# Banded attention with sinks, then a top-2 mixture-of-experts layer

A Trainium2 kernel in raw Bass, and a series of changes to it. Each change is traced through the code, then its result is given.

The kernel normalises the rows of four batches, projects them to queries, keys and values, and runs banded attention with sinks over 32 groups of 16 units each. As a batch's attention ends, a routing stage normalises the result, takes a softmax over 8 experts, picks two per row, counts positions, and scatters rows into expert slots in DRAM. Eight experts then run over their slots, and each row gathers and adds its two weighted results. Each engine has its own program, written with explicit semaphores and buffers. On VectorE the routing stage is `dve_route`, whose helper `step` raises `s_route` by one and then waits for a numbered value counted from 14 increments per batch.

## The kernel

This version passes the check below. Parts that the changes do not touch are left out, as marked.

~~~python
from contextlib import ExitStack
import concourse.bass as bass
from concourse import mybir
from concourse.alu_op_type import AluOpType as ALU
F32 = mybir.dt.float32
F32R = mybir.dt.float32r
U32 = mybir.dt.uint32
ACT = mybir.ActivationFunctionType
AX = mybir.AxisListType.X
P = 128
B, L, D = 4, 512, 256
T = B * L
TILES = T // P
TPB = L // P
KC = D // P
NKV, QM, HD = 8, 4, 64
NQ = NKV * QM
GROUPS = B * NKV
BAND = 64
GW = QM * HD + 2 * HD
RH = HD // 4
PAIRS = QM // 2
UNITS = QM * TPB
E, HID, CAP, TOPK = 8, 1024, 640, 2
HC = HID // P
SLOTT = CAP // P
HALF = CAP // 2
EPS = 1e-5
SCALE = HD ** -0.5
MASKED = -3.0e38
NOWHERE = 1.0e6
LAG = 4
CHUNK, RING5 = 2, 4
RING = 8
def moe_layer(nc, x, w_qkv, w_out, sink, gate_w, w1, b1, w2, b2, rope, out):
    ctx = ExitStack()
    with ctx:
        slot_rows = nc.dram_tensor("slot_rows", (E * CAP, D), F32, kind="Internal").ap()
        x_parts = nc.dram_tensor("x_parts", (B, P, 2 * KC * L), F32, kind="Internal").ap()
        expert_rows = nc.dram_tensor("expert_rows", (E * CAP, D), F32, kind="Internal").ap()
        def sem(name):
            return ctx.enter_context(nc.semaphore(name))
        def sb(name, shape, dt=F32, c=ctx):
            return c.enter_context(nc.sbuf_tensor(name, shape, dt))
        banks = [ctx.enter_context(nc.psum_tensor(f"bank{i}", [P, 512], F32)) for i in range(8)]
        FFN2 = banks[3:8]
        SCORE, TURN = banks[0:2], banks[2:4]
        OUT, PROJ, QTURN, KTURN = banks[4], banks[5], banks[6], banks[7]
        LN_TILES = TILES - TPB
        x_sb = sb("x_sb", [P, TILES, D])
        identity = sb("identity", [P, P])
        stats = sb("stats", [P, LN_TILES, 6])
        mean_var = sb("mean_var", [P, LN_TILES, 2])
        var_eps = sb("var_eps", [P, LN_TILES])
        std = sb("std", [P, LN_TILES])
        rstd0 = sb("rstd0", [P, LN_TILES])
        newton = sb("newton", [P, LN_TILES])
        rstd = sb("rstd", [P, LN_TILES])
        gate_sb = sb("gate_sb", [P, KC, E])
        xn2 = sb("xn2", [P, TPB, D])
        x2T = sb("x2T", [P, TPB * KC, P])
        before = sb("before", [P, P])
        ones = sb("ones", [P, P])
        iota8 = sb("iota8", [P, E])
        logit_max = sb("logit_max", [P, TPB])
        gates = sb("gates", [P, TPB, E])
# ... lines 67 to 79 left out
        slot_f = sb("slot_f", [P, TPB, TOPK])
        skip_f = sb("skip_f", [P, TPB, TOPK])
        scatter_idx = sb("scatter_idx", [P, TPB * TOPK], U32)
        gather_idx = sb("gather_idx", [P, TILES * TOPK], U32)
        item_w = sb("item_w", [P, TILES * TOPK])
        s_const = sem("s_const")
        s_x_in = [sem(f"s_x_in{b}") for b in range(B)]
        s_w0_in = sem("s_w0_in")
        s_wo_in = sem("s_wo_in")
        s_sink_in = sem("s_sink_in")
        s_weights_in = sem("s_weights_in")
        s_weights2_in = sem("s_weights2_in")
        s_small_in = sem("s_small_in")
        s_gate_in = sem("s_gate_in")
        s_bias_in = sem("s_bias_in")
        s_rows_gone = sem("s_rows_gone")
        s_pool = sem("s_pool")
        s_hi = sem("s_hi")
        s_pool2 = sem("s_pool2")
        s_ln = sem("s_ln")
        s_sink = sem("s_sink")
        s_denom = sem("s_denom")
        s_place = sem("s_place")
        s_route = sem("s_route")
        s_top = sem("s_top")
        s_first = sem("s_first")
        s_passed = sem("s_passed")
        s_var = sem("s_var")
        s_std = sem("s_std")
        s_norm = sem("s_norm")
        s_norm_turned = sem("s_norm_turned")
        s_xT_hi = sem("s_xT_hi")
        s_xT_lo = sem("s_xT_lo")
        s_parts_out = sem("s_parts_out")
        s_wq_hi = sem("s_wq_hi")
        s_wq_lo = sem("s_wq_lo")
        s_xcur = sem("s_xcur")
        s_batch = sem("s_batch")
        s_proj = sem("s_proj")
        s_proj_out = sem("s_proj_out")
        s_v = sem("s_v")
# ... lines 121 to 124 left out
        s_scores = sem("s_scores")
        s_neg_max = sem("s_neg_max")
        s_probs = sem("s_probs")
        s_turned = sem("s_turned")
# ... lines 129 to 177 left out
        MASK_W = 2 * L - P
# ... lines 179 to 227 left out
        AHEAD = {
# ... lines 229 to 232 left out
        def start_ahead(eng, name):
            for s in AHEAD[name]:
                eng.sem_inc(s, 1)
        def later(n):
            return not isinstance(n, int) or n > 0
        def plain(eng):
            eng.sem_inc(s_passed, 1)
        x_rows = x.rearrange("b (t p) d -> p (b t) d", p=P)
        out_rows = out.rearrange("b (t p) d -> p (b t) d", p=P)
        PROJ_AT = {-15: 0, -13: 1, -11: 2, -7: 3}
        QK_AT = {-11: 0, -8: 1, -5: 2, -2: 3}
        PV_AT = {13 + 8 * p + c: (p, c) for p in range(PAIRS) for c in range(TPB)}
        SINK_AT = {8: 0, 16: 1}
        RECIP_AT = {11: 0, 17: 1}
        WIDEN_AT = {13: 0, 19: 1}
        HEADS_AT = {17: 0, 25: 1}
        Y_AT = {27: 0, 29: 1}
        def period(step, g, j, prev=True, cur=True, nxt=True, also=None, b=None):
            for n in range(UNITS):
                if cur:
                    step(n, g, j, int(nxt), b)
                if prev:
                    step(n + UNITS, g - 1, 1 - j, int(cur) + int(nxt), b)
                if nxt:
                    step(n - UNITS, g + 1, 1 - j, 2, b)
                if also:
                    also(n)
        ROUTE_FROM = -4
        TURN2_AT = {3: 0, 6: 1}
        LOGITS_AT = 7
        COUNT_AT = 12
        def all_periods(eng, step, route):
            def route_first(b):
                return lambda n: route(n - UNITS, b, False) if n - UNITS >= ROUTE_FROM else None
# ... lines 267 to 282 left out
        def xT_part(n, part):
            b, t = divmod(n, TPB)
            if b == 0:
                return xcur[:, part, :, t * P:(t + 1) * P]
            return probs_t[b][:, part * KC:(part + 1) * KC, t * P:(t + 1) * P].bitcast(F32R)
        NORM_BANKS = banks[0:4]
        WQ_RAW = [(first, buf.rearrange("p h q -> p (h q)")[:, 0:KC * n * GW]
                   .rearrange("p (c s n) -> p c s n", c=KC, n=GW), n)
                  for first, buf, n in [(0, heads_sb[:, :, :], 1), (1, probs_ring[:, :, :], 5), (6, probs_t[0][:, :, :], 2)]]
        def wq_raw(a, b):
            for first, view, n in WQ_RAW:
                if first <= a and b <= first + n:
                    return view[:, :, a - first:b - first, :]
        block = ctx.enter_context(nc.Block())
        @block.sync
        def _(sp):
            sp.dma_start(x_sb[:, 0:TPB, :], x_rows[:, 0:TPB, :]).then_inc(s_x_in[0], 16)
            QW, KW = NQ * HD, NKV * HD
            parts = [(0, QM * HD, 0), (QM * HD, HD, QW), (QM * HD + HD, HD, QW + KW)]
            def load_wq(first, n, done):
                for kc in range(KC):
                    rows = w_qkv[kc * P:(kc + 1) * P, :]
                    for at, width, col in parts:
                        a = col + first * width
                        sp.dma_start(wq_raw(first, first + n)[:, kc, :, at:at + width],
                                     rows[:, a:a + n * width].rearrange("p (g n) -> p g n", n=width)).then_inc(done, 16)
# ... lines 309 to 320 left out
            for b in range(1, B):
                sp.wait_ge(s_xT_hi, (b + 1) * TPB)
                sp.wait_ge(s_xT_lo, (b + 1) * TPB)
                sp.dma_start(x_parts[b], probs_t[b][:, :, :].rearrange("p c q -> p (c q)")).then_inc(s_parts_out, 16)
            sp.wait_ge(s_const, 3)
            sp.dma_start(slot_rows.rearrange("(p j) d -> p j d", p=P),
                         x2T[:, 0:KC, :].rearrange("p c d -> p (c d)").unsqueeze(1)
                         .broadcast_to([P, E * CAP // P, D])).then_inc(s_zero_rows, 16)
            sp.wait_ge(s_proj, GROUPS * TPB)
            sp.dma_start(w1_raw[:, :, :], w1[0].rearrange("(c p) n -> p c n", p=P)).then_inc(s_w1_in, 16)
# ... lines 331 to 333 left out
            sp.dma_start(b2_sb[:, :, :].rearrange("p e d -> p (e d)"),
                         b2.rearrange("(a e) d -> a (e d)", a=1).partition_broadcast(P)
                         .rearrange("p a n -> p (a n)")).then_inc(s_bias_in, 16)
            sp.wait_ge(s_scattered, 16 * TILES * TOPK)
            def slots_in(e):
                sp.dma_start(slots[:, :, :], slot_rows[bass.ds(e * CAP, CAP), :]
                             .rearrange("(p j) d -> p j d", j=SLOTT)).then_inc(s_slots_in, 16)
            def rows_out(e):
                sp.wait_ge(s_expert_sb, SLOTT * e + SLOTT)
                sp.dma_start(expert_rows[bass.ds(e * CAP, CAP), :].rearrange("(p j) d -> p j d", j=SLOTT),
                             expert_sb[:, :, :]).then_inc(s_expert_out, 16)
# ... lines 345 to 369 left out
        def _(pool):
            start_ahead(pool, "pool")
            steps = [0]
            def own(ins):
                steps[0] += 1
                ins.then_inc(s_pool, 1)
                pool.wait_ge(s_pool, steps[0])
            own(nc.gpsimd.memset(identity[:, :], 0.0))
            nc.gpsimd.affine_select(out=identity[:, :], in_=identity[:, :], compare_op=ALU.not_equal, fill=1.0,
                                    base=0, pattern=[[-1, P]], channel_multiplier=1).then_inc(s_const, 1)
            pool.wait_ge(s_const, 1)
            nc.gpsimd.tensor_copy(identity_r[:, :], identity[:, :]).then_inc(s_const, 1)
            nc.gpsimd.memset(x2T[:, 0:KC, :], 0.0)
            own(nc.gpsimd.memset(mask[:, :], MASKED))
            own(nc.gpsimd.affine_select(out=mask[:, :], in_=mask[:, :], compare_op=ALU.is_ge, fill=0.0,
                                        base=L - P, pattern=[[-1, MASK_W]], channel_multiplier=1))
            nc.gpsimd.affine_select(out=mask[:, :], in_=mask[:, :], compare_op=ALU.is_ge, fill=0.0,
                                    base=BAND - 1 - (L - P), pattern=[[1, MASK_W]],
                                    channel_multiplier=-1).then_inc(s_const, 1)
            before_group = steps[0]
            ROT_STEPS = 4
            def split(g, t):
# ... lines 392 to 396 left out
                NH = QM + 1
# ... lines 398 to 403 left out
                base = before_group + q * ROT_STEPS
                nc.gpsimd.tensor_tensor(a, rot, cos.broadcast_to([P, NH, 2, RH]), ALU.mult).then_inc(s_pool, 1)
                nc.gpsimd.tensor_tensor(c[:, :, 0, :], rot[:, :, 1, :], sin.broadcast_to([P, NH, RH]),
                                        ALU.mult).then_inc(s_pool, 1)
                nc.gpsimd.tensor_tensor(c[:, :, 1, :], rot[:, :, 0, :], nsin.broadcast_to([P, NH, RH]),
                                        ALU.mult).then_inc(s_pool, 1)
                pool.wait_ge(s_pool, base + 3)
                nc.gpsimd.tensor_tensor(rot, a, c, ALU.add).then_inc(s_pool, 1)
                pool.wait_ge(s_pool, base + 4)
                plain(pool)
# ... lines 414 to 423 left out
            def keep_v(g, j):
                if later(2 * g - 2):
                    pool.wait_ge(s_pv, 2 * g - 2 + 1)
                plain(pool)
                nc.gpsimd.tensor_copy(v_sb[j][:, :, :], v_next[:, :, :]).then_inc(s_v, 1)
            pool.wait_ge(s_small_in, 16)
            def group(g, j, routed=None):
                for t in range(TPB):
                    split(g, t)
                keep_v(g, j)
                if routed is not None:
                    for t in range(TPB):
                        scatter(routed, t)
            def scatter(b, t):
                if t == 0:
                    pool.wait_ge(s_routed, b + 1)
                plain(pool)
                for k in range(TOPK):
                    c = t * TOPK + k
                    nc.gpsimd.indirect_dma_start(
                        slot_rows, bass.IndirectOffsetOnAxis(ap=scatter_idx[:, c:c + 1], axis=0),
                        xn2[:, t, :], None, bounds_check=E * CAP - 1, oob_is_err=False).then_inc(s_scattered, 16)
            group(0, 0)
            nc.gpsimd.memset(ones[:, :], 1.0)
# ... lines 448 to 451 left out
            nc.gpsimd.affine_select(out=before[:, :], in_=before[:, :], compare_op=ALU.is_gt, fill=0.0, base=0,
                                    pattern=[[1, P]], channel_multiplier=-1).then_inc(s_const, 1)
            for g in range(1, 4):
                group(g, g % 2)
            pool.wait_ge(s_parts_out, 16 * (B - 1))
            pool.wait_ge(s_zero_rows, 16)
            with pool.Fori(0, B - 1) as b:
# ... lines 459 to 469 left out
                group(b * NKV + (NKV + 3), 1, routed=b)
                pool.wait_ge(s_scattered, b * (16 * TPB * TOPK) + 16 * TPB * TOPK)
                pool.sem_inc(s_rows_gone, 1)
            with pool.Fori(0, NKV // 2 - 2) as i:
# ... lines 474 to 496 left out
        def _(act):
            def root(n):
                act.wait_ge(s_var, n + 1)
                nc.scalar.activation(std[:, 0:(TPB, LN_TILES)[n]], var_eps[:, 0:(TPB, LN_TILES)[n]],
                                     ACT.Sqrt).then_inc(s_std, 1)
            def norm_hi(n):
                act.wait_ge(s_norm_turned, n + 1)
                nc.scalar.activation(xT_part(n, 0), NORM_BANKS[n % 4][:, 0:D].rearrange("p (c q) -> p c q", c=KC),
                                     ACT.Copy).then_inc(s_xT_hi, 1)
            def wq_hi(a, b):
                nc.scalar.activation(w_qkv_hi[:, :, a:b, :], wq_raw(a, b), ACT.Copy).then_inc(s_wq_hi, 1)
            def proj_out(g, t):
                q = g * TPB + t
                act.wait_ge(s_proj, q + 1)
                if later(q - 1):
                    act.wait_ge(s_split, q - 1)
                if t == 0 and later(g):
                    act.wait_ge(s_v, g)
                nc.scalar.activation(qk_sb[t % 2][:, :], PROJ[:, 0:GW - HD], ACT.Copy)
                nc.scalar.activation(v_next[:, t, :], PROJ[:, GW - HD:GW], ACT.Copy).then_inc(s_proj_out, 1)
            def k_out(g, j, t):
                act.wait_ge(s_qk_turned, g * TPB + t + 1)
                nc.scalar.activation(k_st[j][:, :, t * P:(t + 1) * P],
                                     KTURN[:, 0:2 * P].rearrange("p (s q) -> p s q", s=2),
                                     ACT.Copy).then_inc(s_k_ready, 1)
            def act_step(n, g, j, follow, routed):
# ... lines 523 to 532 left out
                if 0 <= n < UNITS:
                    act.wait_ge(s_neg_max, g * UNITS + n + 1)
                    nc.scalar.activation(probs[n % RING][:, :], probs[n % RING][:, :], ACT.Exp,
                                         bias=neg_max[j][:, n:n + 1], scale=-1.0,
                                         accum_out=sums[j][:, n:n + 1]).then_inc(s_probs, 1)
                u = n - LAG
                if 0 <= u < UNITS and u % 2 == 1:
                    h, t = divmod(u, TPB)
                    act.wait_ge(s_turned, g * UNITS + u + 1)
# ... lines 542 to 544 left out
                        act.wait_ge(s_parts_out, 16 * (B - 1))
                    nc.scalar.activation(probs_t[h][:, :, t * P:(t + 1) * P],
                                         TURN[1][:, :].rearrange("p (c q) -> p c q", c=TPB),
                                         ACT.Copy).then_inc(s_probs_t[1], 1)
                if n in SINK_AT:
                    p = SINK_AT[n]
                    act.wait_ge(s_sink_arg, 2 * g + p + 1)
                    nc.scalar.activation(sink_exp[:, 8 * p:8 * p + 8], sink_arg[:, 8 * p:8 * p + 8],
                                         ACT.Exp).then_inc(s_sink_exp, 1)
            act.wait_ge(s_w0_in, 16 * 3 * KC)
            wq_hi(0, 1)
            root(0)
            for n in range(TPB):
                norm_hi(n)
            proj_out(0, 0)
            proj_out(0, 1)
            root(1)
            proj_out(0, 2)
            k_out(0, 0, 0)
            act.wait_ge(s_weights_in, 16 * 3 * KC)
            wq_hi(1, 2)
            for n in range(TPB, 2 * TPB):
                norm_hi(n)
            wq_hi(2, 6)
            proj_out(0, 3)
            k_out(0, 0, 1)
            for n in range(2 * TPB, 3 * TPB):
                norm_hi(n)
            act.wait_ge(s_weights2_in, 16 * 3 * KC)
            wq_hi(6, 8)
            k_out(0, 0, 2)
            for n in range(3 * TPB, 4 * TPB):
                norm_hi(n)
            k_out(0, 0, 3)
            def act_route(r, b, last):
                if r == 0:
                    act.wait_ge(s_var, b + 3)
                    nc.scalar.activation(std[:, 0:TPB], var_eps[:, 0:TPB], ACT.Sqrt).then_inc(s_std, 1)
                if r == min(TURN2_AT):
                    act.wait_ge(s_zero_rows, 16)
                if r in TURN2_AT:
                    half = TURN2_AT[r]
                    act.wait_ge(s_norm2_turned, b * 2 + half + 1)
                    nc.scalar.activation(x2T[:, half * 4:half * 4 + 4, :],
                                         KTURN[:, :].rearrange("p (c q) -> p c q", c=4),
                                         ACT.Copy).then_inc(s_x2T, 1)
                if r == LOGITS_AT + 1:
                    act.wait_ge(s_shifted, b + 1)
                    nc.scalar.activation(gates[:, :, :], gates[:, :, :], ACT.Exp).then_inc(s_gate_exp, 1)
            all_periods(act, act_step, act_route)
            act.wait_ge(s_residual, 2 * GROUPS + 1)
# ... lines 596 to 599 left out
            def w1_split(e):
                act.wait_ge(s_w1_in, e * 16 + 16)
                if later(e):
                    act.wait_ge(s_hidden, e * HC)
                nc.scalar.activation(w1_hi[:, :, :], w1_raw[:, :, :], ACT.Copy).then_inc(s_w1_hi, 1)
                if later(e):
                    act.wait_ge(s_relu, e * HC)
                nc.scalar.activation(b1_cur[:, :], b1_sb[:, bass.ds(e, 1), :].rearrange("p a c -> p (a c)"),
                                     ACT.Copy).then_inc(s_b1, 1)
            def w2_split(e):
                act.wait_ge(s_w2_in, e * 16 + 16)
                if later(e):
                    act.wait_ge(s_expert, e * SLOTT)
                nc.scalar.activation(w2_hi[:, :, :], w2_raw[:, :, :], ACT.Copy).then_inc(s_w2_hi, 1)
            def slots_split(e):
                for c in range(3):
                    act.wait_ge(s_slots_turned, e * 3 + (c + 1))
                    n0, n1 = c * 512, min(KC * CAP, c * 512 + 512)
                    nc.scalar.activation(slots_hi[:, n0:n1], banks[c][:, 0:n1 - n0],
                                         ACT.Copy).then_inc(s_slots_hi, 1)
# ... lines 620 to 642 left out
        def _(dve):
            start_ahead(dve, "dve")
            LN_STEPS = [0, 2 * TPB + 5, 2 * TPB + 5 + 2 * LN_TILES + 5]
            def layernorm(n, first, tiles):
                k = LN_STEPS[n] + 2 * tiles
                for t in range(tiles):
                    if t % TPB == 0:
                        dve.wait_ge(s_x_in[(first + t) // TPB], 16)
                    nc.vector.bn_stats(stats[:, t, :], x_sb[:, first + t, :]).then_inc(s_ln, 1)
                    dve.wait_ge(s_ln, LN_STEPS[n] + 2 * t + 1)
                    nc.vector.bn_aggr(mean_var[:, t, :], stats[:, t, :]).then_inc(s_ln, 1)
                dve.wait_ge(s_ln, k)
                nc.vector.tensor_scalar(var_eps[:, 0:tiles], mean_var[:, 0:tiles, 1], EPS, None, ALU.add).then_inc(s_var, 1)
                dve.wait_ge(s_std, n + 1)
                nc.vector.reciprocal(rstd0[:, 0:tiles], std[:, 0:tiles]).then_inc(s_ln, 1)
                dve.wait_ge(s_ln, k + 1)
                nc.vector.tensor_tensor(newton[:, 0:tiles], rstd0[:, 0:tiles], rstd0[:, 0:tiles], ALU.mult).then_inc(s_ln, 1)
                dve.wait_ge(s_ln, k + 2)
                nc.vector.tensor_tensor(newton[:, 0:tiles], newton[:, 0:tiles], var_eps[:, 0:tiles],
                                        ALU.mult).then_inc(s_ln, 1)
                dve.wait_ge(s_ln, k + 3)
                nc.vector.tensor_scalar(newton[:, 0:tiles], newton[:, 0:tiles], -0.5, 1.5,
                                        ALU.mult, ALU.add).then_inc(s_ln, 1)
                dve.wait_ge(s_ln, k + 4)
                nc.vector.tensor_tensor(rstd[:, 0:tiles], rstd0[:, 0:tiles], newton[:, 0:tiles], ALU.mult).then_inc(s_ln, 1)
                dve.wait_ge(s_ln, k + 5)
            def normalise(n, t):
                if n >= TPB:
                    dve.wait_ge(s_norm_turned, n - TPB + 1)
                nc.vector.tensor_scalar(xn2[:, n % TPB, :], x_sb[:, n, :], mean_var[:, t, 0:1],
                                        rstd[:, t:t + 1], ALU.subtract, ALU.mult).then_inc(s_norm, 1)
            def norm_lo(n):
                dve.wait_ge(s_xT_hi, n + 1)
                nc.vector.tensor_tensor(xT_part(n, 1), NORM_BANKS[n % 4][:, 0:D].rearrange("p (c q) -> p c q", c=KC),
                                        xT_part(n, 0).bitcast(F32), ALU.subtract).then_inc(s_xT_lo, 1)
            def wq_lo(a, b, n):
                dve.wait_ge(s_wq_hi, n)
                nc.vector.tensor_tensor(w_qkv_lo[:, :, a:b, :], wq_raw(a, b), w_qkv_hi[:, :, a:b, :].bitcast(F32),
                                        ALU.subtract).then_inc(s_wq_lo, 1)
            def q_out(g, j, t):
                dve.wait_ge(s_qk_turned, g * TPB + t + 1)
                nc.vector.tensor_copy(q_st[j][:, :, t * P:(t + 1) * P],
                                      QTURN[:, :].rearrange("p (h q) -> p h q", h=QM)).then_inc(s_q_ready, 1)
            def sinks(g, j):
                cols = sink_all[:, bass.ds((g % NKV) * QM, QM)]
                nc.vector.tensor_copy(sink_cur[:, j, :], cols).then_inc(s_sink, 1)
                nc.vector.tensor_scalar(sink_neg[:, j, :], cols, -1.0, None, ALU.mult).then_inc(s_sink, 1)
            def dve_step(n, g, j, follow, routed):
                if n == -1:
                    sinks(g, j)
                if 0 <= n < UNITS:
                    U = g * UNITS + n
                    h, t = divmod(n, TPB)
                    dve.wait_ge(s_scores, U + 1)
                    if n == 0:
                        dve.wait_ge(s_sink, 2 * g + 2)
                    if later(U - RING + 1):
                        dve.wait_ge(s_turned, U - RING + 1)
                    plain(dve)
                    nc.vector.tensor_tensor_reduce(
                        probs[n % RING][:, :], SCORE[n % 2][:, :], mask[:, L - P - t * P:2 * L - P - t * P], -SCALE,
                        sink_neg[:, j, h:h + 1], ALU.add, ALU.min, neg_max[j][:, n:n + 1]).then_inc(s_neg_max, 1)
                u = n - LAG
                if 0 <= u < UNITS and u % 2 == 0:
                    h, t = divmod(u, TPB)
                    dve.wait_ge(s_turned, g * UNITS + u + 1)
                    if later(2 * g - 1 + h // 2):
                        dve.wait_ge(s_pv, 2 * g - 1 + h // 2 + 1)
                    elif u < 2:
                        dve.wait_ge(s_parts_out, 16 * (B - 1))
                    nc.vector.tensor_copy(probs_t[h][:, :, t * P:(t + 1) * P],
                                          TURN[0][:, :].rearrange("p (c q) -> p c q", c=TPB)
                                          ).then_inc(s_probs_t[0], 1)
                if n in SINK_AT:
                    p = SINK_AT[n]
                    dve.wait_ge(s_neg_max, g * UNITS + 8 * p + 8)
                    nc.vector.tensor_tensor(
                        sink_arg[:, 8 * p:8 * p + 8].rearrange("p (h t) -> p h t", t=TPB),
                        neg_max[j][:, 8 * p:8 * p + 8].rearrange("p (h t) -> p h t", t=TPB),
                        sink_cur[:, j, 2 * p:2 * p + 2].unsqueeze(2).broadcast_to([P, 2, TPB]),
                        ALU.add).then_inc(s_sink_arg, 1)
                if n in RECIP_AT:
                    p = RECIP_AT[n]
                    dve.wait_ge(s_probs, g * UNITS + 8 * p + 8)
                    dve.wait_ge(s_sink_exp, 2 * g + p + 1)
                    nc.vector.tensor_tensor(denom[:, 8 * p:8 * p + 8], sums[j][:, 8 * p:8 * p + 8],
                                            sink_exp[:, 8 * p:8 * p + 8], ALU.add).then_inc(s_denom, 1)
                    dve.wait_ge(s_denom, 4 * g + 2 * p + 1)
                    nc.vector.reciprocal(recip[:, 8 * p:8 * p + 8], denom[:, 8 * p:8 * p + 8]).then_inc(s_denom, 1)
                    dve.wait_ge(s_denom, 4 * g + 2 * p + 2)
                    if later(2 * g + p):
                        dve.wait_ge(s_recip_wide, 2 * g + p)
                    nc.vector.tensor_copy(recip_cols[:, :, :, :],
                                          recip[:, 8 * p:8 * p + 8].rearrange("p (h t) -> p t h", t=TPB)
                                          .unsqueeze(3).broadcast_to([P, TPB, 2, HD])).then_inc(s_recip, 1)
                if n in HEADS_AT:
                    p = HEADS_AT[n]
                    dve.wait_ge(s_pv, 2 * g + p + 1 + 1)
                    dve.wait_ge(s_recip_sb, 2 * g + p + 1)
                    if later(2 * g):
                        dve.wait_ge(s_y, 2 * g + 1)
                    nc.vector.tensor_tensor(heads[p][:, :], OUT[:, :], recip_sb[:, :], ALU.mult).then_inc(s_heads, 1)
                if n - 1 in Y_AT:
                    half = Y_AT[n - 1]
# ... lines 747 to 750 left out
                    nc.vector.tensor_tensor(rows, rows, PROJ[:, :].rearrange("p (t d) -> p t d", t=2),
                                            ALU.add).then_inc(s_residual, 1)
                if n in QK_AT:
                    q_out(g, j, QK_AT[n])
            nc.vector.memset(placed[:, :], 0.0).then_inc(s_place, 1)
            layernorm(0, 0, TPB)
            for n in range(TPB):
# ... lines 758 to 770 left out
                for n in range(b * TPB, b * TPB + TPB):
                    norm_lo(n)
            q_out(0, 0, 3)
            dve.wait_ge(s_sink_in, 16)
            sinks(0, 0)
            wq_lo(6, 8, 4)
            def dve_route(r, b, last):
                def step(ins, n):
                    ins.then_inc(s_route, 1)
                    dve.wait_ge(s_route, b * 14 + n)
                def ln(ins, n):
                    ins.then_inc(s_ln, 1)
                    dve.wait_ge(s_ln, b * 13 + (LN_STEPS[2] + n))
                if r < 0:
                    t = r - ROUTE_FROM
                    dve.wait_ge(s_residual, b * (2 * NKV) + (2 * NKV + t // 2))
                    plain(dve)
                    ln(nc.vector.bn_stats(stats[:, t, :], x_sb[:, bass.ds(b * TPB + t, 1), :]
                                          .rearrange("p a d -> p (a d)")), 2 * t + 1)
                    plain(dve)
                    nc.vector.bn_aggr(mean_var[:, t, :], stats[:, t, :]).then_inc(s_ln, 1)
                if r == 0:
                    dve.wait_ge(s_ln, b * 13 + (LN_STEPS[2] + 8))
                    nc.vector.tensor_scalar(var_eps[:, 0:TPB], mean_var[:, 0:TPB, 1], EPS, None, ALU.add).then_inc(s_var, 1)
                if r == 1:
                    dve.wait_ge(s_std, b + 3)
# ... lines 797 to 803 left out
                if r in (2, 3):
                    for t in (2 * r - 4, 2 * r - 3):
                        nc.vector.tensor_scalar(xn2[:, t, :],
                                                x_sb[:, bass.ds(b * TPB + t, 1), :].rearrange("p a d -> p (a d)"),
                                                mean_var[:, t, 0:1], rstd[:, t:t + 1],
                                                ALU.subtract, ALU.mult).then_inc(s_norm2, 1)
                if r == LOGITS_AT + 1:
                    dve.wait_ge(s_logits, b + 1)
                    logits = PROJ[:, 0:TPB * E].rearrange("p (t e) -> p t e", e=E)
                    step(nc.vector.tensor_reduce(logit_max[:, :], logits, AX, ALU.max), 1)
                    nc.vector.tensor_tensor(gates[:, :, :], logits,
                                            logit_max[:, :].unsqueeze(2).broadcast_to([P, TPB, E]),
                                            ALU.subtract).then_inc(s_shifted, 1)
                if r == LOGITS_AT + 2:
                    dve.wait_ge(s_gate_exp, b + 1)
                    step(nc.vector.tensor_reduce(gate_sum[:, :], gates[:, :, :], AX, ALU.add), 2)
                    step(nc.vector.reciprocal(gate_sum[:, :], gate_sum[:, :]), 3)
                    step(nc.vector.tensor_tensor(gates[:, :, :], gates[:, :, :],
                                                 gate_sum[:, :].unsqueeze(2).broadcast_to([P, TPB, E]), ALU.mult), 4)
                    plain(dve)
                    for t in range(TPB):
                        nc.vector.max(top_val[:, t, :], gates[:, t, :]).then_inc(s_top, 1)
                if r == LOGITS_AT + 3:
                    dve.wait_ge(s_top, b * (2 * TPB) + TPB)
                    plain(dve)
                    for t in range(TPB):
                        nc.vector.max_index(top_idx[:, t, :], top_val[:, t, :], gates[:, t, :]).then_inc(s_top, 1)
                    dve.wait_ge(s_top, b * (2 * TPB) + 2 * TPB)
                    step(nc.vector.tensor_copy(top_e[:, :, :], top_idx[:, :, 0:TOPK]), 5)
                if r == COUNT_AT - 1:
                    for c in range(TOPK):
                        ins = nc.vector.tensor_tensor(onehot[:, :, c, :],
                                                      iota8[:, :].unsqueeze(1).broadcast_to([P, TPB, E]),
                                                      top_e[:, :, c].unsqueeze(2).broadcast_to([P, TPB, E]), ALU.is_equal)
                    step(ins, 6)
                    nc.vector.tensor_tensor(count[:, :, :], onehot[:, :, 0, :], onehot[:, :, 1, :],
                                            ALU.add).then_inc(s_count, 1)
                if r == COUNT_AT:
                    step(nc.vector.tensor_tensor(top_sum[:, :], top_val[:, :, 0], top_val[:, :, 1], ALU.add), 7)
                    step(nc.vector.tensor_scalar(top_sum[:, :], top_sum[:, :], 1e-8, None, ALU.add), 8)
                    step(nc.vector.reciprocal(top_sum[:, :], top_sum[:, :]), 9)
                    nc.vector.tensor_tensor(top_w[:, :, :], top_val[:, :, 0:TOPK],
                                            top_sum[:, :].unsqueeze(2).broadcast_to([P, TPB, TOPK]), ALU.mult)
                if r == COUNT_AT + 1:
                    dve.wait_ge(s_prefix, b + 1)
                    dve.wait_ge(s_place, b + 1)
                    counts = KTURN[:, 0:(TPB + 1) * E].rearrange("p (t e) -> p t e", e=E)
                    step(nc.vector.tensor_tensor(prefix[:, :, :], counts[:, 0:TPB, :],
                                                 placed[:, :].unsqueeze(1).broadcast_to([P, TPB, E]), ALU.add), 10)
                    nc.vector.tensor_tensor(placed[:, :], placed[:, :], counts[:, TPB, :], ALU.add).then_inc(s_place, 1)
                if r == COUNT_AT + 1:
                    step(nc.vector.tensor_tensor(picked[:, :, :, :], onehot[:, :, :, :],
                                                 prefix[:, :, :].unsqueeze(2).broadcast_to([P, TPB, TOPK, E]),
                                                 ALU.mult), 11)
                    step(nc.vector.tensor_reduce(position[:, :, :], picked[:, :, :, :], AX, ALU.add), 12)
                if r == 14:
                    nc.vector.tensor_scalar(valid[:, :, :], position[:, :, :], float(CAP), None, ALU.is_lt)
                    nc.vector.tensor_scalar(slot_f[:, :, :], top_e[:, :, :], float(CAP), None, ALU.mult)
                    step(nc.vector.tensor_scalar(position[:, :, :], position[:, :, :], float(CAP - 1), None, ALU.min), 13)
                if r == 15:
                    nc.vector.tensor_tensor(item_w[:, bass.ds(b * (TPB * TOPK), TPB * TOPK)]
                                            .rearrange("p (t c) -> p t c", c=TOPK),
                                            top_w[:, :, :], valid[:, :, :], ALU.mult)
                    nc.vector.tensor_scalar(skip_f[:, :, :], valid[:, :, :], -NOWHERE, NOWHERE, ALU.mult, ALU.add)
                    step(nc.vector.tensor_tensor(slot_f[:, :, :], slot_f[:, :, :], position[:, :, :], ALU.add), 14)
                    nc.vector.tensor_copy(gather_idx[:, bass.ds(b * (TPB * TOPK), TPB * TOPK)]
                                          .rearrange("p (t c) -> p t c", c=TOPK), slot_f[:, :, :])
                    nc.vector.tensor_tensor(scatter_idx[:, :].rearrange("p (t c) -> p t c", c=TOPK), slot_f[:, :, :],
                                            skip_f[:, :, :], ALU.add).then_inc(s_routed, 1)
            dve.wait_ge(s_const, 4)
            all_periods(dve, dve_step, dve_route)
            def slots_split(e):
                for c in range(3):
                    n0, n1 = c * 512, min(KC * CAP, c * 512 + 512)
                    dve.wait_ge(s_slots_hi, e * 3 + (c + 1))
                    nc.vector.tensor_tensor(slots_lo[:, n0:n1], banks[c][:, 0:n1 - n0],
                                            slots_hi[:, n0:n1].bitcast(F32), ALU.subtract).then_inc(s_slots_lo, 1)
            def hidden_split(e):
                if later(e):
                    dve.wait_ge(s_expert, e * SLOTT)
                for c in range(HC):
                    n = e * HC + c
                    dve.wait_ge(s_relu, n + 1)
                    nc.vector.tensor_copy(hidden_hi[:, c, :], hidden[c % 2][:, :]).then_inc(s_hidden_hi, 1)
                    dve.wait_ge(s_hidden_hi, n + 1)
                    nc.vector.tensor_tensor(hidden_lo[:, c, :], hidden[c % 2][:, :],
                                            hidden_hi[:, c, :].bitcast(F32), ALU.subtract).then_inc(s_hidden_lo, 1)
            def rows_out(e):
                if later(e):
                    dve.wait_ge(s_expert_out, e * 16)
                for s in range(SLOTT):
                    dve.wait_ge(s_expert, e * SLOTT + (s + 1))
                    nc.vector.tensor_tensor(expert_sb[:, s, :], FFN2[s][:, 0:D],
                                            b2_sb[:, bass.ds(e, 1), :].rearrange("p a d -> p (a d)"),
                                            ALU.add).then_inc(s_expert_sb, 1)
            slots_split(0)
            hidden_split(0)
# ... lines 901 to 908 left out
            for q in range(TILES // CHUNK):
                i, lap = q % RING5, q // RING5
                dve.wait_ge(s_gathered[i], 16 * CHUNK * TOPK * (lap + 1))
                if later(16 * lap):
                    dve.wait_ge(s_out[i], 16 * lap)
                for t in range(CHUNK):
                    n = q * CHUNK + t
                    nc.vector.scalar_tensor_tensor(combined[i][:, t, :], gathered[i][:, 2 * t, :],
                                                   item_w[:, 2 * n:2 * n + 1], x_sb[:, n, :],
                                                   ALU.mult, ALU.add).then_inc(s_first, 1)
                dve.wait_ge(s_first, CHUNK * (q + 1))
                for t in range(CHUNK):
# ... lines 921 to 926 left out
        def _(pe):
            start_ahead(pe, "pe")
            pe.wait_ge(s_const, 2)
            def turn_norm(n):
                pe.wait_ge(s_norm, n + 1)
                if n >= 4:
                    pe.wait_ge(s_xT_lo, n - 3)
                for kc in range(KC):
                    ins = nc.tensor.transpose(NORM_BANKS[n % 4][:, kc * P:(kc + 1) * P],
                                              xn2[:, n % TPB, kc * P:(kc + 1) * P], identity[:, :])
                ins.then_inc(s_norm_turned, 1)
            def project(g, t, routed=None):
                q = g * TPB + t
                if t == 0:
# ... lines 941 to 957 left out
                ins.then_inc(s_proj, 1)
            def turn_qk(g, t, routed=None):
                q = g * TPB + t
                pe.wait_ge(s_split, q + 1)
# ... lines 962 to 980 left out
            def pe_step(n, g, j, follow, routed):
                if 0 <= n < UNITS:
                    h, t = divmod(n, TPB)
                    U = g * UNITS + n
# ... lines 985 to 987 left out
                    if later(U - 1):
                        pe.wait_ge(s_neg_max, U - 1)
                    for s in range(2):
                        ins = nc.tensor.matmul(SCORE[n % 2][:, :], q_st[j][:, h, t * P:(t + 1) * P],
# ... lines 992 to 1063 left out
            pe.wait_ge(s_gate_in, 16)
            pe.wait_ge(s_const, 4)
            def pe_route(r, b, last):
                if r in TURN2_AT:
                    half = TURN2_AT[r]
# ... lines 1069 to 1101 left out
            pe.wait_ge(s_shifted, B)
            nc.tensor.transpose(PROJ[:, 0:E * HC], b1_rows[:, :], identity[0:E * HC, 0:E * HC]).then_inc(s_b1_turned, 1)
            def turn_slots(e):
                pe.wait_ge(s_slots_in, e * 16 + 16)
                if later(e):
                    pe.wait_ge(s_slots_lo, e * 3)
                    pe.wait_ge(s_hidden, e * HC)
                for m in range(KC * SLOTT):
                    kc, s = divmod(m, SLOTT)
                    ins = nc.tensor.transpose(banks[m // 4][:, (m % 4) * P:(m % 4 + 1) * P],
                                              slots[:, s, kc * P:(kc + 1) * P], identity[:, :])
                    if m % 4 == 3 or m == KC * SLOTT - 1:
                        ins.then_inc(s_slots_turned, 1)
# ... lines 1115 to 1133 left out
            def to_rows(e):
                pe.wait_ge(s_w2_lo, e + 1)
                for s in range(SLOTT):
                    for c in range(HC):
                        if s == 0:
                            pe.wait_ge(s_hidden_lo, e * HC + (c + 1))
                        for m, (a, w) in enumerate(W2X):
                            ins = nc.tensor.matmul(FFN2[s][:, 0:D], a[:, c, s * P:(s + 1) * P], w[:, c, :],
                                                   start=(c == 0 and m == 0), stop=(c == HC - 1 and m == 2))
                    ins.then_inc(s_expert, 1)
# ... lines 1144 to 1154 left out
def rope_tables():
    import numpy as np
    freq = (np.float32(1.0 / 1024.0) ** np.linspace(0.0, 1.0, RH, dtype=np.float32)).astype(np.float32)
    theta = np.arange(L, dtype=np.float32)[:, None] * freq[None, :]
    tables = np.stack([np.cos(theta), np.sin(theta), -np.sin(theta)], axis=1).astype(np.float32)
    return np.ascontiguousarray(tables.reshape(TPB, P, 3, RH).transpose(1, 0, 2, 3))
_INS = ["L0_attn_x", "L0_attn_W_qkv", "L0_attn_W_out", "L0_attn_s", "L0_ffn_gating_w",
        "L0_ffn_w1", "L0_ffn_b1", "L0_ffn_w2", "L0_ffn_b2"]
def kernel(**inputs):
# ... lines 1164 to 1168 left out
    for name in _INS:
        a = np.ascontiguousarray(inputs[name])
        arrays[f"in_{name}"] = a
        args.append(nc.dram_tensor(f"in_{name}", a.shape, F32, kind="ExternalInput").ap())
    arrays["rope"] = rope_tables()
    args.append(nc.dram_tensor("rope", arrays["rope"].shape, F32, kind="ExternalInput").ap())
    args.append(nc.dram_tensor("out", (B, L, D), F32, kind="ExternalOutput").ap())
# ... lines 1176 to 1179 left out
~~~

## The check

Each version is built for the chip and then run in the instruction-level simulator with its race detector on. The run must end, and the outputs must be finite and agree with the reference within bounds. A version can fail by a data race (a PSUM bank conflict among them), a semaphore race, a deadlock, NaN or inf, wrong values, a read of memory that it has not written, or a refusal by the build. The simulator fills memory that was never written with NaN and refuses most reads of bytes that still belong to an earlier tile.

## Change 1, to the kernel above

~~~diff
--- before.py
+++ after.py
@@ -854,12 +854,12 @@
                 if r == COUNT_AT + 1:
                     step(nc.vector.tensor_tensor(picked[:, :, :, :], onehot[:, :, :, :],
                                                  prefix[:, :, :].unsqueeze(2).broadcast_to([P, TPB, TOPK, E]),
-                                                 ALU.mult), 11)
-                    step(nc.vector.tensor_reduce(position[:, :, :], picked[:, :, :, :], AX, ALU.add), 12)
+                                                 ALU.mult), 9)
+                    step(nc.vector.tensor_reduce(position[:, :, :], picked[:, :, :, :], AX, ALU.add), 10)
                 if r == 14:
                     nc.vector.tensor_scalar(valid[:, :, :], position[:, :, :], float(CAP), None, ALU.is_lt)
                     nc.vector.tensor_scalar(slot_f[:, :, :], top_e[:, :, :], float(CAP), None, ALU.mult)
-                    step(nc.vector.tensor_scalar(position[:, :, :], position[:, :, :], float(CAP - 1), None, ALU.min), 13)
+                    step(nc.vector.tensor_scalar(position[:, :, :], position[:, :, :], float(CAP - 1), None, ALU.min), 11)
                 if r == 15:
                     nc.vector.tensor_tensor(item_w[:, bass.ds(b * (TPB * TOPK), TPB * TOPK)]
                                             .rearrange("p (t c) -> p t c", c=TOPK),
~~~

The change lowers the `s_route` numbers that three `step` calls wait for, those after the writes of `picked`, `position` and the clamped `position`, from 11, 12 and 13 to 9, 10 and 11. Two things are to be checked: whether the wait after the `picked` multiply covers that multiply before `tensor_reduce` reads `picked`, and whether the waits after both `position` writes cover them before `position` is next read.

`step` adds one to `s_route` and then waits for `b * 14 + n`. The printed calls are numbered 1 to 14, so the n-th call of a batch makes the n-th increment. When the `picked` multiply is issued, the `prefix` step has already waited for 10, and the multiply makes increment 11. Its wait now asks for 9, which was reached before the multiply was issued, so it holds nothing. `tensor_reduce` comes next and reads `picked`. The Trainium skill's page on VectorE perf modes states that the DRAIN does not make a same-engine read-after-write safe without a semaphore. The read of `picked` is unordered against its write.

The reduce makes increment 12 and waits for 10, and the clamp makes 13 and waits for 11. Both values lie behind the count as well, so neither wait covers its write of `position` before the reads at `r == 14` and `r == 15`. These faults are in the same batch but are issued later, so the race on `picked` is met first.

Verdict: it fails with a data race.

Result: the version failed with a data race.

~~~text
RaceCondition: Single-core race (core 0)
READ(picked) without proper synchronization with prior op WRITE(picked) which is DVE instruction #690, but this READ is only synchronized with DVE instructions through #688.
Prior Instruction I-4505 : DVE TensorTensor out=[dt.float32@picked_set:[[64, 128], [1, 64]]] in=[dt.float32@onehot_set:[[64, 128], [1, 64]], dt.float32@prefix_set:[[32, 128], [8, 4], [0, 2], [1, 8]]] op=AluOpType.mult  update:S[s_route]++1
Current Instruction I-4507 : DVE TensorReduce wait:S[s_route]>=R[DVE_tmp_4488] out=[dt.float32@position_set:[[8, 128], [1, 8]]] in=[dt.float32@picked_set:[[64, 128], [8, 8], [1, 8]]] op=AluOpType.add axis=AxisListType.X  update:S[s_route]++1
~~~

## Change 2, to the kernel above

~~~diff
--- before.py
+++ after.py
@@ -49,6 +49,7 @@
         LN_TILES = TILES - TPB
         x_sb = sb("x_sb", [P, TILES, D])
         identity = sb("identity", [P, P])
+        early = sb("early", [P, 1])
         stats = sb("stats", [P, LN_TILES, 6])
         mean_var = sb("mean_var", [P, LN_TILES, 2])
         var_eps = sb("var_eps", [P, LN_TILES])
@@ -93,6 +94,7 @@
         s_gate_in = sem("s_gate_in")
         s_bias_in = sem("s_bias_in")
         s_rows_gone = sem("s_rows_gone")
+        s_dve = sem("s_dve")
         s_pool = sem("s_pool")
         s_hi = sem("s_hi")
         s_pool2 = sem("s_pool2")
@@ -108,6 +110,7 @@
         s_std = sem("s_std")
         s_norm = sem("s_norm")
         s_norm_turned = sem("s_norm_turned")
+        s_early = sem("s_early")
         s_xT_hi = sem("s_xT_hi")
         s_xT_lo = sem("s_xT_lo")
         s_parts_out = sem("s_parts_out")
@@ -551,6 +554,10 @@
                     act.wait_ge(s_sink_arg, 2 * g + p + 1)
                     nc.scalar.activation(sink_exp[:, 8 * p:8 * p + 8], sink_arg[:, 8 * p:8 * p + 8],
                                          ACT.Exp).then_inc(s_sink_exp, 1)
+            def load_table(func):
+                nc.scalar.activation(early[:, :], identity[:, 0:1], func).then_inc(s_early, 1)
+            act.wait_ge(s_const, 1)
+            load_table(ACT.Sqrt)
             act.wait_ge(s_w0_in, 16 * 3 * KC)
             wq_hi(0, 1)
             root(0)
@@ -559,6 +566,7 @@
             proj_out(0, 0)
             proj_out(0, 1)
             root(1)
+            load_table(ACT.Exp)
             proj_out(0, 2)
             k_out(0, 0, 0)
             act.wait_ge(s_weights_in, 16 * 3 * KC)
@@ -577,9 +585,13 @@
                 norm_hi(n)
             k_out(0, 0, 3)
             def act_route(r, b, last):
+                if r == -1 and isinstance(b, int):
+                    load_table(ACT.Sqrt)
                 if r == 0:
                     act.wait_ge(s_var, b + 3)
                     nc.scalar.activation(std[:, 0:TPB], var_eps[:, 0:TPB], ACT.Sqrt).then_inc(s_std, 1)
+                    if last:
+                        load_table(ACT.Exp)
                 if r == min(TURN2_AT):
                     act.wait_ge(s_zero_rows, 16)
                 if r in TURN2_AT:
@@ -658,11 +670,9 @@
                 dve.wait_ge(s_ln, k + 1)
                 nc.vector.tensor_tensor(newton[:, 0:tiles], rstd0[:, 0:tiles], rstd0[:, 0:tiles], ALU.mult).then_inc(s_ln, 1)
                 dve.wait_ge(s_ln, k + 2)
-                nc.vector.tensor_tensor(newton[:, 0:tiles], newton[:, 0:tiles], var_eps[:, 0:tiles],
-                                        ALU.mult).then_inc(s_ln, 1)
+                nc.vector.tensor_tensor(newton[:, 0:tiles], newton[:, 0:tiles], var_eps[:, 0:tiles], ALU.mult).then_inc(s_ln, 1)
                 dve.wait_ge(s_ln, k + 3)
-                nc.vector.tensor_scalar(newton[:, 0:tiles], newton[:, 0:tiles], -0.5, 1.5,
-                                        ALU.mult, ALU.add).then_inc(s_ln, 1)
+                nc.vector.tensor_scalar(newton[:, 0:tiles], newton[:, 0:tiles], -0.5, 1.5, ALU.mult, ALU.add).then_inc(s_ln, 1)
                 dve.wait_ge(s_ln, k + 4)
                 nc.vector.tensor_tensor(rstd[:, 0:tiles], rstd0[:, 0:tiles], newton[:, 0:tiles], ALU.mult).then_inc(s_ln, 1)
                 dve.wait_ge(s_ln, k + 5)
@@ -700,8 +710,8 @@
                         dve.wait_ge(s_turned, U - RING + 1)
                     plain(dve)
                     nc.vector.tensor_tensor_reduce(
-                        probs[n % RING][:, :], SCORE[n % 2][:, :], mask[:, L - P - t * P:2 * L - P - t * P], -SCALE,
-                        sink_neg[:, j, h:h + 1], ALU.add, ALU.min, neg_max[j][:, n:n + 1]).then_inc(s_neg_max, 1)
+                        probs[n % RING][:, :], SCORE[n % 2][:, :], mask[:, L - P - t * P:2 * L - P - t * P], -SCALE, sink_neg[:, j, h:h + 1],
+                        ALU.add, ALU.min, neg_max[j][:, n:n + 1]).then_inc(s_neg_max, 1)
                 u = n - LAG
                 if 0 <= u < UNITS and u % 2 == 0:
                     h, t = divmod(u, TPB)
~~~

The change adds small activations through `load_table` that write a one-column `early` at several points of the scalar engine's program, and declares two semaphores; the remaining edits rewrap lines. Two things are to be checked: whether the repeated writes of `early[:, :]` are ordered among themselves with no wait on `s_early`, and whether `s_const` at 1 covers the write of `identity[:, 0:1]`.

`early` and `s_early` are named only by the added lines, and none of them waits for `s_early`. Between the first `Sqrt` write and the `Exp` write behind `root(1)` stand four `norm_hi` calls. Their `s_norm_turned` descends from `s_std`, raised by an activation issued behind the first write. The last batch has no such chain. At `r == -1` it writes `early` with `Sqrt`. At `r == 0` it waits `act.wait_ge(s_var, b + 3)`, writes `std`, and writes `early` again with `Exp`. VectorE raises `s_var` after waiting for its own `s_ln`, behind its own `s_residual`. That batch starts at `s_residual` 3 * 16 + 16 = 64, raised in the last of the 32 groups, so no later attention activation feeds the signal. The `Exp` write of `early` therefore races with the `Sqrt` write. Nothing reads `early`, so a chip would not be harmed; the race detector's rule is what is broken.

The first increment of `s_const` is attached to the `affine_select` that finishes `identity`, after the memset was waited for through `own`. The wait for 1 covers that write.

Verdict: it fails with a data race.

Result: the version failed with a data race.

~~~text
RaceCondition: Single-core race (core 0)
WRITE(early) without proper synchronization with prior op WRITE(early) which is Activation instruction #1317, but this WRITE is only synchronized with Activation instructions through #1316.
Prior Instruction I-2861 : ACT Activation out=[dt.float32@early_set:[[1, 128], [1, 1]]] in=[dt.float32@identity_set:[[128, 128], [1, 1]], 0, 1, 0] func=ActivationFunctionType.Sqrt  update:S[s_early]++1
Current Instruction I-2864 : ACT Activation out=[dt.float32@early_set:[[1, 128], [1, 1]]] in=[dt.float32@identity_set:[[128, 128], [1, 1]], 0, 1, 0] func=ActivationFunctionType.Exp  update:S[s_early]++1
~~~

## Change 3, to the kernel above

~~~diff
--- before.py
+++ after.py
@@ -839,17 +839,15 @@
                     nc.vector.tensor_tensor(count[:, :, :], onehot[:, :, 0, :], onehot[:, :, 1, :],
                                             ALU.add).then_inc(s_count, 1)
                 if r == COUNT_AT:
-                    step(nc.vector.tensor_tensor(top_sum[:, :], top_val[:, :, 0], top_val[:, :, 1], ALU.add), 7)
-                    step(nc.vector.tensor_scalar(top_sum[:, :], top_sum[:, :], 1e-8, None, ALU.add), 8)
-                    step(nc.vector.reciprocal(top_sum[:, :], top_sum[:, :]), 9)
-                    nc.vector.tensor_tensor(top_w[:, :, :], top_val[:, :, 0:TOPK],
+                    step(nc.vector.reciprocal(top_sum[:, :], top_sum[:, :]), 7)
+                    nc.vector.tensor_tensor(top_w[:, :, :], top_w[:, :, :],
                                             top_sum[:, :].unsqueeze(2).broadcast_to([P, TPB, TOPK]), ALU.mult)
                 if r == COUNT_AT + 1:
                     dve.wait_ge(s_prefix, b + 1)
                     dve.wait_ge(s_place, b + 1)
                     counts = KTURN[:, 0:(TPB + 1) * E].rearrange("p (t e) -> p t e", e=E)
                     step(nc.vector.tensor_tensor(prefix[:, :, :], counts[:, 0:TPB, :],
-                                                 placed[:, :].unsqueeze(1).broadcast_to([P, TPB, E]), ALU.add), 10)
+                                                 placed[:, :].unsqueeze(1).broadcast_to([P, TPB, E]), ALU.add), 8)
                     nc.vector.tensor_tensor(placed[:, :], placed[:, :], counts[:, TPB, :], ALU.add).then_inc(s_place, 1)
                 if r == COUNT_AT + 1:
                     step(nc.vector.tensor_tensor(picked[:, :, :, :], onehot[:, :, :, :],
~~~

The change drops the additions that form `top_sum` at `COUNT_AT`, scales `top_w` in place, and renumbers the reciprocal's step to 7 and the `prefix` step to 8. Two things are to be checked: whether `s_route` can reach the numbers the unchanged steps from `picked` onward wait for, and whether `top_sum` and `top_w` are written for the batch before `COUNT_AT` reads them.

Only `step` raises `s_route`, on VectorE itself. With the two additions gone, steps 1 to 6, the reciprocal and `prefix` make eight increments, and the `picked` multiply makes the ninth. Its unchanged call waits for `b * 14 + 11`. In batch 0 the count stands at 9, and the engine that would raise it is the one waiting. That is a deadlock, at `r == COUNT_AT + 1`, which is 13.

At `COUNT_AT`, r = 12, the first instruction is now `nc.vector.reciprocal(top_sum[:, :], top_sum[:, :])`. The two removed lines were the ones that formed `top_sum` from `top_val`. The printed blocks from `LOGITS_AT + 1` to `COUNT_AT - 1` write `logit_max`, `gates`, `gate_sum`, `top_val`, `top_idx`, `top_e`, `onehot` and `count`, and neither `top_sum` nor `top_w`. In the first batch the reciprocal therefore reads `top_sum` bytes that were never written. The in-place multiply reads `top_w` in the same state one instruction later.

The reciprocal at r = 12 precedes both that multiply and the wait at r = 13, so the read of unwritten `top_sum` is met first.

Verdict: it reads memory that it has not written, or goes out of bounds.

Result: the version read memory that it had not written, or went out of bounds.

~~~text
RuntimeError: Attempt to read data for sbuf tensor top_sum (id: 27) accessed memory that's uninitialized
~~~

## Change 4, to the kernel above

~~~diff
--- before.py
+++ after.py
@@ -49,6 +49,7 @@
         LN_TILES = TILES - TPB
         x_sb = sb("x_sb", [P, TILES, D])
         identity = sb("identity", [P, P])
+        early = sb("early", [P, 4])
         stats = sb("stats", [P, LN_TILES, 6])
         mean_var = sb("mean_var", [P, LN_TILES, 2])
         var_eps = sb("var_eps", [P, LN_TILES])
@@ -93,6 +94,7 @@
         s_gate_in = sem("s_gate_in")
         s_bias_in = sem("s_bias_in")
         s_rows_gone = sem("s_rows_gone")
+        s_dve = sem("s_dve")
         s_pool = sem("s_pool")
         s_hi = sem("s_hi")
         s_pool2 = sem("s_pool2")
@@ -108,6 +110,7 @@
         s_std = sem("s_std")
         s_norm = sem("s_norm")
         s_norm_turned = sem("s_norm_turned")
+        s_early = sem("s_early")
         s_xT_hi = sem("s_xT_hi")
         s_xT_lo = sem("s_xT_lo")
         s_parts_out = sem("s_parts_out")
@@ -551,6 +554,10 @@
                     act.wait_ge(s_sink_arg, 2 * g + p + 1)
                     nc.scalar.activation(sink_exp[:, 8 * p:8 * p + 8], sink_arg[:, 8 * p:8 * p + 8],
                                          ACT.Exp).then_inc(s_sink_exp, 1)
+            def load_table(func, n):
+                nc.scalar.activation(early[:, n:n + 1], identity[:, 0:1], func).then_inc(s_early, 1)
+            act.wait_ge(s_const, 1)
+            load_table(ACT.Sqrt, 0)
             act.wait_ge(s_w0_in, 16 * 3 * KC)
             wq_hi(0, 1)
             root(0)
@@ -559,6 +566,7 @@
             proj_out(0, 0)
             proj_out(0, 1)
             root(1)
+            load_table(ACT.Exp, 1)
             proj_out(0, 2)
             k_out(0, 0, 0)
             act.wait_ge(s_weights_in, 16 * 3 * KC)
@@ -658,11 +666,9 @@
                 dve.wait_ge(s_ln, k + 1)
                 nc.vector.tensor_tensor(newton[:, 0:tiles], rstd0[:, 0:tiles], rstd0[:, 0:tiles], ALU.mult).then_inc(s_ln, 1)
                 dve.wait_ge(s_ln, k + 2)
-                nc.vector.tensor_tensor(newton[:, 0:tiles], newton[:, 0:tiles], var_eps[:, 0:tiles],
-                                        ALU.mult).then_inc(s_ln, 1)
+                nc.vector.tensor_tensor(newton[:, 0:tiles], newton[:, 0:tiles], var_eps[:, 0:tiles], ALU.mult).then_inc(s_ln, 1)
                 dve.wait_ge(s_ln, k + 3)
-                nc.vector.tensor_scalar(newton[:, 0:tiles], newton[:, 0:tiles], -0.5, 1.5,
-                                        ALU.mult, ALU.add).then_inc(s_ln, 1)
+                nc.vector.tensor_scalar(newton[:, 0:tiles], newton[:, 0:tiles], -0.5, 1.5, ALU.mult, ALU.add).then_inc(s_ln, 1)
                 dve.wait_ge(s_ln, k + 4)
                 nc.vector.tensor_tensor(rstd[:, 0:tiles], rstd0[:, 0:tiles], newton[:, 0:tiles], ALU.mult).then_inc(s_ln, 1)
                 dve.wait_ge(s_ln, k + 5)
@@ -700,8 +706,8 @@
                         dve.wait_ge(s_turned, U - RING + 1)
                     plain(dve)
                     nc.vector.tensor_tensor_reduce(
-                        probs[n % RING][:, :], SCORE[n % 2][:, :], mask[:, L - P - t * P:2 * L - P - t * P], -SCALE,
-                        sink_neg[:, j, h:h + 1], ALU.add, ALU.min, neg_max[j][:, n:n + 1]).then_inc(s_neg_max, 1)
+                        probs[n % RING][:, :], SCORE[n % 2][:, :], mask[:, L - P - t * P:2 * L - P - t * P], -SCALE, sink_neg[:, j, h:h + 1],
+                        ALU.add, ALU.min, neg_max[j][:, n:n + 1]).then_inc(s_neg_max, 1)
                 u = n - LAG
                 if 0 <= u < UNITS and u % 2 == 0:
                     h, t = divmod(u, TPB)
~~~

The change adds a four-column `early`, two semaphores and a `load_table` helper that runs one `Sqrt` and one `Exp` activation ahead of need; the remaining edits rewrap lines. Two things are to be checked: whether `act.wait_ge(s_const, 1)` covers the write of `identity[:, 0:1]` and can always be met, and whether the two `load_table` calls write columns of `early` that nothing else touches.

Pool begins with `start_ahead`, which only increments semaphores, then the memset of `identity` through `own`, which waits for `s_pool`. The `affine_select` that completes `identity` carries the first increment of `s_const`, and Pool waits for 1 before it issues the copy that makes 2. `s_const` at 1 therefore means that both writes of `identity` have finished. Nothing in this opening of Pool's program waits on the scalar engine, so `act.wait_ge(s_const, 1)` is always met. The later `Exp` call stands behind the same wait in the same program. The printed code writes `identity` nowhere else, and PE only reads it.

`early` has four columns. `load_table(ACT.Sqrt, 0)` writes column 0 and `load_table(ACT.Exp, 1)` writes column 1, each once and outside any loop. No other line names `early`, so these two writes meet no other access and need no order between them. `s_early` is raised twice and `s_dve` never; no line waits for either. The column read holds 0 or 1, so both functions give finite values. The rewrapped lines keep their operands.

Verdict: it passes the check.

Result: the version passed the check.

## Change 5, on top of change 4

~~~diff
--- before.py
+++ after.py
@@ -585,9 +585,13 @@
                 norm_hi(n)
             k_out(0, 0, 3)
             def act_route(r, b, last):
+                if r == -1 and isinstance(b, int):
+                    load_table(ACT.Sqrt, 2)
                 if r == 0:
                     act.wait_ge(s_var, b + 3)
                     nc.scalar.activation(std[:, 0:TPB], var_eps[:, 0:TPB], ACT.Sqrt).then_inc(s_std, 1)
+                    if last:
+                        load_table(ACT.Exp, 3)
                 if r == min(TURN2_AT):
                     act.wait_ge(s_zero_rows, 16)
                 if r in TURN2_AT:
@@ -783,7 +787,7 @@
             def dve_route(r, b, last):
                 def step(ins, n):
                     ins.then_inc(s_route, 1)
-                    dve.wait_ge(s_route, b * 14 + n)
+                    dve.wait_ge(s_route, b * 12 + n)
                 def ln(ins, n):
                     ins.then_inc(s_ln, 1)
                     dve.wait_ge(s_ln, b * 13 + (LN_STEPS[2] + n))
@@ -826,10 +830,10 @@
                     step(nc.vector.reciprocal(gate_sum[:, :], gate_sum[:, :]), 3)
                     step(nc.vector.tensor_tensor(gates[:, :, :], gates[:, :, :],
                                                  gate_sum[:, :].unsqueeze(2).broadcast_to([P, TPB, E]), ALU.mult), 4)
+                if r == LOGITS_AT + 3:
                     plain(dve)
                     for t in range(TPB):
                         nc.vector.max(top_val[:, t, :], gates[:, t, :]).then_inc(s_top, 1)
-                if r == LOGITS_AT + 3:
                     dve.wait_ge(s_top, b * (2 * TPB) + TPB)
                     plain(dve)
                     for t in range(TPB):
~~~

The change adds two `load_table` calls in `act_route`, sets the per-batch base of the `s_route` waits to `b * 12`, and moves the `nc.vector.max` loop to `LOGITS_AT + 3`. Two things are to be checked: whether each batch increments `s_route` exactly 12 times, so that every `step` wait covers its own instruction, and whether columns 2 and 3 of `early` are each written only once.

The `step` calls of `dve_route` are numbered 1 to 14, and each adds one to `s_route`. Moving the `nc.vector.max` loop removes none of them, since that loop counts on `s_top`. A batch still makes 14 increments, while the base of its waits is now `b * 12`. In batch 0 the base is 0 and every wait matches its own increment. Batch 0 ends with `s_route` at 14.

In batch 1 the first call is the `tensor_reduce` that writes `logit_max`. It makes increment 15, but its wait asks for 12 + 1 = 13, which 14 already meets. The next instruction is the subtraction into `gates`, which reads `logit_max`. The Trainium skill's page on VectorE perf modes says a following operation can read a `tensor_reduce` result stale when no semaphore stands between. The read of `logit_max` races with its write.

Column 3 of `early` is written only under `if last:`, and column 2 only at `r == -1` with an integer `b`. Both differ from columns 0 and 1, and no line reads `early`, so nothing in the routing depends on them.

Verdict: it fails with a data race.

Result: the version failed with a data race.

~~~text
RaceCondition: Single-core race (core 0)
READ(logit_max) without proper synchronization with prior op WRITE(logit_max) which is DVE instruction #1164, but this READ is only synchronized with DVE instructions through #1158.
Prior Instruction I-4377 : DVE TensorReduce wait:S[s_logits]>=R[DVE_tmp_4302] out=[dt.float32@logit_max_set:[[4, 128], [1, 4]]] in=[dt.float32@bank5_set:[[512, 128], [8, 4], [1, 8]]] op=AluOpType.max axis=AxisListType.X  update:S[s_route]++1
Current Instruction I-4383 : DVE TensorTensor wait:S[s_route]>=R[DVE_tmp_4380] out=[dt.float32@gates_set:[[32, 128], [1, 32]]] in=[dt.float32@bank5_set:[[512, 128], [1, 32]], dt.float32@logit_max_set:[[4, 128], [1, 4], [0, 8]]] op=AluOpType.subtract  update:S[s_shifted]++1
~~~

## Change 6, on top of change 4

~~~diff
--- before.py
+++ after.py
@@ -49,7 +49,7 @@
         LN_TILES = TILES - TPB
         x_sb = sb("x_sb", [P, TILES, D])
         identity = sb("identity", [P, P])
-        early = sb("early", [P, 4])
+        early = sb("early", [P, 1])
         stats = sb("stats", [P, LN_TILES, 6])
         mean_var = sb("mean_var", [P, LN_TILES, 2])
         var_eps = sb("var_eps", [P, LN_TILES])
@@ -554,10 +554,10 @@
                     act.wait_ge(s_sink_arg, 2 * g + p + 1)
                     nc.scalar.activation(sink_exp[:, 8 * p:8 * p + 8], sink_arg[:, 8 * p:8 * p + 8],
                                          ACT.Exp).then_inc(s_sink_exp, 1)
-            def load_table(func, n):
-                nc.scalar.activation(early[:, n:n + 1], identity[:, 0:1], func).then_inc(s_early, 1)
+            def load_table(func):
+                nc.scalar.activation(early[:, :], identity[:, 0:1], func).then_inc(s_early, 1)
             act.wait_ge(s_const, 1)
-            load_table(ACT.Sqrt, 0)
+            load_table(ACT.Sqrt)
             act.wait_ge(s_w0_in, 16 * 3 * KC)
             wq_hi(0, 1)
             root(0)
@@ -566,7 +566,7 @@
             proj_out(0, 0)
             proj_out(0, 1)
             root(1)
-            load_table(ACT.Exp, 1)
+            load_table(ACT.Exp)
             proj_out(0, 2)
             k_out(0, 0, 0)
             act.wait_ge(s_weights_in, 16 * 3 * KC)
@@ -585,9 +585,13 @@
                 norm_hi(n)
             k_out(0, 0, 3)
             def act_route(r, b, last):
+                if r == -1 and isinstance(b, int):
+                    load_table(ACT.Sqrt)
                 if r == 0:
                     act.wait_ge(s_var, b + 3)
                     nc.scalar.activation(std[:, 0:TPB], var_eps[:, 0:TPB], ACT.Sqrt).then_inc(s_std, 1)
+                    if last:
+                        load_table(ACT.Exp)
                 if r == min(TURN2_AT):
                     act.wait_ge(s_zero_rows, 16)
                 if r in TURN2_AT:
@@ -855,17 +859,17 @@
                     dve.wait_ge(s_place, b + 1)
                     counts = KTURN[:, 0:(TPB + 1) * E].rearrange("p (t e) -> p t e", e=E)
                     step(nc.vector.tensor_tensor(prefix[:, :, :], counts[:, 0:TPB, :],
-                                                 placed[:, :].unsqueeze(1).broadcast_to([P, TPB, E]), ALU.add), 10)
+                                                 placed[:, :].unsqueeze(1).broadcast_to([P, TPB, E]), ALU.add), 8)
                     nc.vector.tensor_tensor(placed[:, :], placed[:, :], counts[:, TPB, :], ALU.add).then_inc(s_place, 1)
                 if r == COUNT_AT + 1:
                     step(nc.vector.tensor_tensor(picked[:, :, :, :], onehot[:, :, :, :],
                                                  prefix[:, :, :].unsqueeze(2).broadcast_to([P, TPB, TOPK, E]),
-                                                 ALU.mult), 11)
-                    step(nc.vector.tensor_reduce(position[:, :, :], picked[:, :, :, :], AX, ALU.add), 12)
+                                                 ALU.mult), 9)
+                    step(nc.vector.tensor_reduce(position[:, :, :], picked[:, :, :, :], AX, ALU.add), 10)
                 if r == 14:
                     nc.vector.tensor_scalar(valid[:, :, :], position[:, :, :], float(CAP), None, ALU.is_lt)
                     nc.vector.tensor_scalar(slot_f[:, :, :], top_e[:, :, :], float(CAP), None, ALU.mult)
-                    step(nc.vector.tensor_scalar(position[:, :, :], position[:, :, :], float(CAP - 1), None, ALU.min), 13)
+                    step(nc.vector.tensor_scalar(position[:, :, :], position[:, :, :], float(CAP - 1), None, ALU.min), 11)
                 if r == 15:
                     nc.vector.tensor_tensor(item_w[:, bass.ds(b * (TPB * TOPK), TPB * TOPK)]
                                             .rearrange("p (t c) -> p t c", c=TOPK),
~~~

The change shrinks `early` to one column shared by all `load_table` calls, adds two such calls in `act_route`, and lowers by two the `s_route` numbers of the steps from `prefix` to the clamped `position`. Two things are to be checked: whether each renumbered wait covers its own write of `prefix`, `picked` or `position`, and whether the repeated writes of `early[:, :]` are ordered without a wait.

Steps 7, 8 and 9 still stand at `COUNT_AT`, and the last of them waits for `b * 14 + 9`. The `prefix` addition, which reads `placed`, then makes increment 10. Its wait now asks for 8, which is already met. The next instruction is `nc.vector.tensor_tensor(placed[:, :], placed[:, :], ...)`, which overwrites `placed`. `dve.wait_ge(s_place, b + 1)` stands ahead of the `prefix` addition and covers only the previous write of `placed`. The write of `placed` is unordered against the read by `prefix`.

The same lag follows. `picked` makes 11 and waits for 9, the reduce makes 12 and waits for 10, and the clamp makes 13 and waits for 11. None covers its own write, but all are issued behind the write of `placed`.

`early` is now one column with no waiter on `s_early`. In the last batch the `Sqrt` write at `r == -1` and the `Exp` write at `r == 0` have only `s_var` between them, raised by VectorE from its own counts. That second race belongs to batch 3, while `placed` is overwritten in batch 0, so `placed` is met first.

Verdict: it fails with a data race.

Result: the version failed with a data race.

~~~text
RaceCondition: Single-core race (core 0)
WRITE(placed) without proper synchronization with prior op READ(placed) which is DVE instruction #688, but this WRITE is only synchronized with DVE instructions through #684.
Prior Instruction I-4505 : DVE TensorTensor wait:S[s_place]>=R[DVE_tmp_4302] out=[dt.float32@prefix_set:[[32, 128], [1, 32]]] in=[dt.float32@bank7_set:[[512, 128], [1, 32]], dt.float32@placed_set:[[8, 128], [0, 4], [1, 8]]] op=AluOpType.add  update:S[s_route]++1
Current Instruction I-4507 : DVE TensorTensor wait:S[s_route]>=R[DVE_tmp_4489] out=[dt.float32@placed_set:[[8, 128], [1, 8]]] in=[dt.float32@placed_set:[[8, 128], [1, 8]], dt.float32@bank7_set+32:[[512, 128], [1, 8]]] op=AluOpType.add  update:S[s_place]++1
~~~

## Change 7, to the kernel above

~~~diff
--- before.py
+++ after.py
@@ -823,19 +823,20 @@
                     plain(dve)
                     for t in range(TPB):
                         nc.vector.max(top_val[:, t, :], gates[:, t, :]).then_inc(s_top, 1)
-                if r == LOGITS_AT + 3:
                     dve.wait_ge(s_top, b * (2 * TPB) + TPB)
                     plain(dve)
                     for t in range(TPB):
                         nc.vector.max_index(top_idx[:, t, :], top_val[:, t, :], gates[:, t, :]).then_inc(s_top, 1)
+                if r == COUNT_AT - 1:
                     dve.wait_ge(s_top, b * (2 * TPB) + 2 * TPB)
-                    step(nc.vector.tensor_copy(top_e[:, :, :], top_idx[:, :, 0:TOPK]), 5)
-                if r == COUNT_AT - 1:
+                    nc.vector.tensor_copy(top_e[:, :, :], top_idx[:, :, 0:TOPK])
+                    step(nc.vector.tensor_tensor(top_sum[:, :], top_val[:, :, 0], top_val[:, :, 1], ALU.add), 5)
                     for c in range(TOPK):
-                        ins = nc.vector.tensor_tensor(onehot[:, :, c, :],
-                                                      iota8[:, :].unsqueeze(1).broadcast_to([P, TPB, E]),
-                                                      top_e[:, :, c].unsqueeze(2).broadcast_to([P, TPB, E]), ALU.is_equal)
-                    step(ins, 6)
+                        nc.vector.tensor_tensor(onehot[:, :, c, :],
+                                                iota8[:, :].unsqueeze(1).broadcast_to([P, TPB, E]),
+                                                top_e[:, :, c].unsqueeze(2).broadcast_to([P, TPB, E]), ALU.is_equal)
+                    nc.vector.tensor_scalar(top_sum[:, :], top_sum[:, :], 1e-8, None, ALU.add)
+                    step(nc.vector.tensor_copy(top_w[:, :, :], top_val[:, :, 0:TOPK]), 6)
                     nc.vector.tensor_tensor(count[:, :, :], onehot[:, :, 0, :], onehot[:, :, 1, :],
                                             ALU.add).then_inc(s_count, 1)
                 if r == COUNT_AT:
~~~

The change moves `max_index` to `LOGITS_AT + 2` and the `top_e` copy to `COUNT_AT - 1`, where it also computes `top_sum` and copies `top_w`, with steps 5 and 6 on other instructions. Two things are to be checked: whether steps 5 and 6 cover the uncounted writes of `top_e` and `onehot` before their reads, and whether the unchanged `COUNT_AT` code keeps `top_w` and the `s_route` numbering right.

At `COUNT_AT - 1` VectorE waits for `s_top` at `b * 8 + 8`, the four `max` and four `max_index` increments. It then issues the uncounted `top_e` copy and the `top_sum` addition, which makes increment 5. The Trainium skill's page on PSUM states that VectorE's queue is strict FIFO, and the passing kernel already relies on that order: its `step(ins, 6)` counts only the second `onehot` write before `count` reads both. The completion of the addition therefore lies behind the `top_e` copy. The wait for 5 covers both before the `onehot` comparisons read `top_e`. Two `onehot` writes and the in-place `top_sum` addition follow uncounted, and then the `top_w` copy makes increment 6. The wait for 6 covers all four before `count` reads `onehot`.

Steps 5 and 6 still make one increment each, so a batch makes 14 and the numbers 7 to 14 keep matching. At `COUNT_AT` step 7 writes `top_sum` anew from `top_val`, step 8 adds 1e-8, step 9 inverts it, and the multiply writes every element of `top_w` from `top_val`. The earlier values of both buffers are overwritten after the wait for 6, so the weights are the same.

Verdict: it passes the check.

Result: the version passed the check.
